# A change to a kernel

A Trainium2 kernel in Tile for eight cores. Each change is traced through the code before it is run; then its result is given, and at the end why.

## The reference

~~~python
import numpy as np
import jax
import jax.numpy as jnp
def _softmax(x, axis=-1):
    return jax.nn.softmax(x, axis=axis)
def _gelu(x):
    return jax.nn.gelu(x, approximate=True)
def _silu(x):
    return jax.nn.silu(x)
def _sigmoid(x):
    return jax.nn.sigmoid(x)
def _layernorm(x, axis=-1, eps=1e-05):
    m = jnp.mean(x, axis=axis, keepdims=True)
    v = jnp.var(x, axis=axis, keepdims=True)
    return (x - m) / jnp.sqrt(v + eps)
def _scatter_add(tgt, idx, src, axis=0):
    return tgt.at[idx].add(src)
def _segment_sum(src, seg, n):
    return jax.ops.segment_sum(src, seg, n)
kernel_name = 'mk_seq_preln_d1_jaxref_r4_24ad5a'
def setup_float32(seed: int=0):
    np.random.seed(seed)
    _w = jnp.asarray
    def _L0_attn_setup():
        import jax, jax.numpy as jnp
        import numpy as np
        import math
        DIM = 256
        NUM_HEADS = 16
        HEAD_DIM = DIM // NUM_HEADS
        MAX_BIAS = 8.0
        SCALE = HEAD_DIM ** (-0.5)
        def _alibi_slopes(n):
            def pow2(n):
                start = 2.0 ** (-2.0 ** (-(math.log2(n) - 3)))
                return [start * start ** i for i in range(n)]
            if math.log2(n).is_integer():
                return pow2(n)
            c = 2 ** math.floor(math.log2(n))
            return pow2(c) + _alibi_slopes(2 * c)[0::2][:n - c]
        def _rotate_half(t):
            t1, t2 = jnp.split(t, 2, axis=-1)
            return jnp.concatenate([-t2, t1], axis=-1)
        key = jax.random.key(0)
        k1, k2, k3, k4 = jax.random.split(key, 4)
        B, N, C = (2, 512, DIM)
        x = jax.random.normal(k1, (B, N, C), dtype=jnp.float32)
        qkv_w = jax.random.normal(k2, (3 * C, C), dtype=jnp.float32) * C ** (-0.5)
        proj_w = jax.random.normal(k3, (C, C), dtype=jnp.float32) * C ** (-0.5)
        proj_b = jax.random.normal(k4, (C,), dtype=jnp.float32) * 0.01
        slopes = jnp.asarray(np.array(_alibi_slopes(NUM_HEADS), dtype=np.float32))
        return {'x': x, 'qkv_w': qkv_w, 'proj_w': proj_w, 'proj_b': proj_b, 'slopes': slopes}
    _L0_attn_in = _L0_attn_setup()
    def _L0_ffn_setup():
        import jax, jax.numpy as jnp
        import numpy as np
        key = jax.random.key(0)
        k1, k2, k3, k4, k5 = jax.random.split(key, 5)
        d_in, d_out, r = (256, 256, 32)
        x = jax.random.normal(k1, (8, 2048, d_in), dtype=jnp.float32)
        W = jax.random.normal(k2, (d_out, d_in), dtype=jnp.float32) * (1.0 / np.sqrt(d_in))
        b = jax.random.normal(k3, (d_out,), dtype=jnp.float32) * 0.01
        V_r = jax.random.normal(k4, (d_in, r), dtype=jnp.float32) * (1.0 / np.sqrt(d_in))
        C = jax.random.normal(k5, (d_out, r), dtype=jnp.float32) * (1.0 / np.sqrt(r))
        return {'x': x, 'W': W, 'b': b, 'V_r': V_r, 'C': C}
    _L0_ffn_in = _L0_ffn_setup()
    _d = {'L0_attn_x': _L0_attn_in['x'], 'L0_attn_qkv_w': _L0_attn_in['qkv_w'], 'L0_attn_proj_w': _L0_attn_in['proj_w'], 'L0_attn_proj_b': _L0_attn_in['proj_b'], 'L0_attn_slopes': _L0_attn_in['slopes'], 'L0_ffn_W': _L0_ffn_in['W'], 'L0_ffn_b': _L0_ffn_in['b'], 'L0_ffn_V_r': _L0_ffn_in['V_r'], 'L0_ffn_C': _L0_ffn_in['C']}
    _x0 = _d['L0_attn_x']
    _d['L0_attn_x'] = jax.random.normal(jax.random.fold_in(jax.random.key(0), 1), (32, 512, 256), dtype=_x0.dtype)
    del _x0
    return _d
def reference_float32(L0_attn_x, L0_attn_qkv_w, L0_attn_proj_w, L0_attn_proj_b, L0_attn_slopes, L0_ffn_W, L0_ffn_b, L0_ffn_V_r, L0_ffn_C):
    def _L0_attn_ref(x, qkv_w, proj_w, proj_b, slopes):
        import jax, jax.numpy as jnp
        import numpy as np
        import math
        DIM = 256
        NUM_HEADS = 16
        HEAD_DIM = DIM // NUM_HEADS
        MAX_BIAS = 8.0
        SCALE = HEAD_DIM ** (-0.5)
        def _alibi_slopes(n):
            def pow2(n):
                start = 2.0 ** (-2.0 ** (-(math.log2(n) - 3)))
                return [start * start ** i for i in range(n)]
            if math.log2(n).is_integer():
                return pow2(n)
            c = 2 ** math.floor(math.log2(n))
            return pow2(c) + _alibi_slopes(2 * c)[0::2][:n - c]
        def _rotate_half(t):
            t1, t2 = jnp.split(t, 2, axis=-1)
            return jnp.concatenate([-t2, t1], axis=-1)
        B, N, C = x.shape
        H, D = (NUM_HEADS, HEAD_DIM)
        qkv = (x @ qkv_w.T).reshape(B, N, 3, H, D).transpose(2, 0, 3, 1, 4)
        q, k, v = (qkv[0], qkv[1], qkv[2])
        inv_freq = 1.0 / 10000.0 ** (jnp.arange(0, D, 2, dtype=jnp.float32) / D)
        freqs = jnp.arange(N, dtype=jnp.float32)[:, None] * inv_freq[None, :]
        sin = jnp.tile(jnp.sin(freqs), (1, 2))
        cos = jnp.tile(jnp.cos(freqs), (1, 2))
        q = q * cos + _rotate_half(q) * sin
        k = k * cos + _rotate_half(k) * sin
        attn = jnp.einsum('bhqd,bhkd->bhqk', q, k) * SCALE
        pos = jnp.arange(N, dtype=jnp.float32)
        diff = pos[None, :] - pos[:, None]
        diff = jnp.where(diff > 0, 0.0, diff)
        alibi = diff[None, :, :] * slopes[:, None, None] * MAX_BIAS
        attn = attn + alibi[None]
        w = jax.nn.softmax(attn, axis=-1)
        out = jnp.einsum('bhqk,bhkd->bhqd', w, v)
        out = out.transpose(0, 2, 1, 3).reshape(B, N, C)
        return out @ proj_w.T + proj_b
    def _L0_ffn_ref(x, W, b, V_r, C):
        import jax, jax.numpy as jnp
        import numpy as np
        base = jnp.einsum('bsd,od->bso', x, W) + b
        correction = jnp.einsum('bsr,or->bso', jnp.einsum('bsd,dr->bsr', x, V_r), C)
        return base + correction
    x = L0_attn_x
    x = x + _L0_attn_ref(_layernorm(x, axis=-1), L0_attn_qkv_w, L0_attn_proj_w, L0_attn_proj_b, L0_attn_slopes)
    x = x + _L0_ffn_ref(_layernorm(x, axis=-1), L0_ffn_W, L0_ffn_b, L0_ffn_V_r, L0_ffn_C)
    return x
_drawn_inputs = setup_float32
def setup_float32(seed=0):
    import zlib
    import numpy as np
    out = dict(_drawn_inputs(seed))
    spreads = {}
    factors = {'L0_attn_proj_b': 6.307, 'L0_ffn_b': 8.0}
    for name, (base, spread) in spreads.items():
        noise = np.random.default_rng([zlib.crc32(name.encode()), seed]).standard_normal(out[name].shape)
        drawn = base * np.exp(spread * noise) if base else spread * noise
        out[name] = jnp.asarray(drawn.astype(out[name].dtype))
    for name, factor in factors.items():
        out[name] = (out[name] * factor).astype(out[name].dtype)
    return out
def setup_inputs():
    return {k: jnp.asarray(v).astype(jnp.bfloat16) for k, v in setup_float32(0).items()}
def reference(**inputs):
    out = reference_float32(**{k: v.astype(jnp.float32) for k, v in inputs.items()})
    return jax.tree.map(lambda v: v.astype(jnp.bfloat16), out)
~~~

## The kernel

This version passes the check below.

~~~python
import numpy as np
import ml_dtypes
from contextlib import ExitStack
import concourse.bass as bass
import concourse.tile as tile
from concourse import mybir
F32 = mybir.dt.float32
BF16 = mybir.dt.bfloat16
ALU = mybir.AluOpType
ACTF = mybir.ActivationFunctionType
ET = mybir.EngineType
NB = 4
H = 16
D = 16
C = 256
S = 512
NBLK = 4
G = 4
P = 128
RING = 48
EPS = 1e-5
NU = NB * G * 16
NT = (NU + 2) // 3
SHIFT = 6.0
DIAG = 66.0
RC_MIN = 1e-35
RC_MAX = 1e4
G_MAX = 19.0
N_OK = NB * G * NBLK * 4 + G
FORCE_SLOW = False
def input_shard_spec():
    return {"L0_attn_x": (("core_a", "core_b", "hbm"), None, None)}
def _trig_table():
    inv_freq = 1.0 / 10000.0 ** (np.arange(0, D, 2, dtype=np.float32) / D)
    freqs = np.arange(S, dtype=np.float32)[:, None] * inv_freq[None, :].astype(np.float32)
    cos = np.tile(np.cos(freqs), (1, 2))
    sin = np.sin(freqs)
    trig = np.concatenate([cos, -sin, sin], axis=1).astype(np.float32)
    trig = trig.reshape(NBLK, P, 32).transpose(1, 0, 2).reshape(P, -1)
    k = np.arange(P, dtype=np.float32)
    m = np.minimum(k[:, None] - k[None, :], 0.0)
    return np.ascontiguousarray(np.concatenate([trig, m], axis=1).astype(np.float32))
def _feature_table():
    tok = np.arange(S)
    qb = tok // P
    rel = (tok % P).astype(np.float32)
    f = np.zeros((S, 2, 32), np.float32)
    for kb in range(3):
        after = (qb > kb).astype(np.float32)
        here = (qb == kb).astype(np.float32)
        f[:, 0, 16 + kb] = -after
        f[:, 1, 16 + kb] = here * (P - rel)
        f[:, 0, 19 + kb] = -after * rel
        f[:, 1, 19 + kb] = here
        f[:, 0, 22 + kb] = -after * P * (qb - kb - 1)
        f[:, 1, 22 + kb] = here
    for kb in range(4):
        here = (qb == kb).astype(np.float32)
        f[:, 0, 25 + kb] = here
        f[:, 1, 25 + kb] = -4.0 * DIAG * here
    t = np.broadcast_to(f.reshape(NBLK, P, 2, 1, 32), (NBLK, P, 2, 4, 32))
    t = t.transpose(1, 0, 2, 3, 4).reshape(P, -1)
    return np.ascontiguousarray(t).astype(ml_dtypes.bfloat16)
def kernel(tc: tile.TileContext, ins: dict, outs: list) -> None:
    nc = tc.nc
    with ExitStack() as es:
        _build(tc, nc, ins, outs[0], es)
def _build(tc, nc, ins, out_d, es):
    x_d = ins["L0_attn_x"]
    groups = [list(range(8))]
    cpool = es.enter_context(tc.tile_pool(name="const", bufs=1))
    xpool = es.enter_context(tc.tile_pool(name="xp", bufs=3))
    wpool = es.enter_context(tc.tile_pool(name="work", bufs=2))
    spool = es.enter_context(tc.tile_pool(name="spsum", bufs=2, space=bass.MemoryType.PSUM))
    mpool = es.enter_context(tc.tile_pool(name="mpsum", bufs=2, space=bass.MemoryType.PSUM))
    ident_d = nc.inline_tensor(np.eye(P, dtype=np.float32).astype(ml_dtypes.bfloat16), name="ident_c")
    mask_d = nc.inline_tensor(np.kron(np.eye(8), np.ones((16, 16))).astype(ml_dtypes.bfloat16), name="mask_c")
    trig_d = nc.inline_tensor(_trig_table(), name="trig_c")
    feat_d = nc.inline_tensor(_feature_table(), name="feat_c")
    x_t = {}
    def load_x(b):
        x_t[b] = xpool.tile([P, NBLK, C], BF16, name="x_t")
        nc.sync.dma_start(out=x_t[b][:], in_=x_d[b].rearrange("(k p) c -> p k c", p=P))
    load_x(0)
    ident = cpool.tile([P, P], BF16, name="ident")
    nc.scalar.dma_start(out=ident[:], in_=ident_d[:])
    wq_nat = cpool.tile([P, 6, C], BF16, name="wq_nat")
    wq_v = ins["L0_attn_qkv_w"].rearrange("(j p) c -> p j c", p=P)
    nc.scalar.dma_start(out=wq_nat[:], in_=wq_v)
    trig = cpool.tile([P, NBLK * 32 + P], F32, name="trig")
    nc.sync.dma_start(out=trig[:], in_=trig_d[:])
    sl = cpool.tile([P, H], BF16, name="sl")
    nc.sync.dma_start(out=sl[:], in_=ins["L0_attn_slopes"][:].partition_broadcast(P))
    qk_tok = []
    for g in range(G):
        t = cpool.tile([P, NBLK, 2, 4, 32], BF16, name=f"qk_tok{g}")
        nc.sync.dma_start(out=t[:].rearrange("p a b c d -> p (a b c d)"), in_=feat_d[:])
        qk_tok.append(t)
    pw_nat = cpool.tile([P, 2, C], BF16, name="pw_nat")
    nc.sync.dma_start(out=pw_nat[:], in_=ins["L0_attn_proj_w"].rearrange("(j p) c -> p j c", p=P))
    fw_nat = cpool.tile([P, 2, C], BF16, name="fw_nat")
    nc.sync.dma_start(out=fw_nat[:], in_=ins["L0_ffn_W"].rearrange("(j p) c -> p j c", p=P))
    vc_nat = cpool.tile([P, 2, 2, 32], BF16, name="vc_nat")
    nc.sync.dma_start(out=vc_nat[:, 0], in_=ins["L0_ffn_V_r"].rearrange("(j p) r -> p j r", p=P))
    nc.sync.dma_start(out=vc_nat[:, 1], in_=ins["L0_ffn_C"].rearrange("(j p) r -> p j r", p=P))
    hmask = cpool.tile([P, P], BF16, name="hmask")
    nc.sync.dma_start(out=hmask[:], in_=mask_d[:])
    brow = cpool.tile([P, 2, C], BF16, name="brow")
    one0 = cpool.tile([P, P], BF16, name="one0")
    ones = cpool.tile([P, 1], BF16, name="ones")
    nc.gpsimd.memset(ones[:], 1.0)
    neghalf = cpool.tile([P, NBLK], F32, name="neghalf")
    nc.gpsimd.memset(neghalf[:], -0.5)
    v_aug = [cpool.tile([P, NBLK, H, 32], BF16, name=f"v_aug{i}") for i in range(2)]
    p_ring = cpool.tile([P, RING, S], BF16, name="p_ring")
    e_t = cpool.tile([P, H, P], BF16, name="e_t")
    a_t = cpool.tile([P, H], F32, name="a_t")
    a4 = cpool.tile([P, H], BF16, name="a4")
    wT = cpool.tile([P, 2, 3 * C], BF16, name="wT")
    pT = cpool.tile([P, 2, C], BF16, name="pT")
    fT = cpool.tile([P, 2, C], BF16, name="fT")
    warm = cpool.tile([P, 1], F32, name="warm")
    shift = cpool.tile([P, 1], F32, name="shift")
    nc.gpsimd.memset(shift[:], -SHIFT)
    diag_c = cpool.tile([P, 1], F32, name="diag_c")
    nc.gpsimd.memset(diag_c[:], DIAG)
    rc_all = cpool.tile([P, NB, G, NBLK, 4], F32, name="rc_all")
    cnt = cpool.tile([P, 3], F32, name="cnt")
    tv = trig[:, 0 : NBLK * 32].rearrange("p (k t) -> p k t", k=NBLK)
    mtab = trig[:, NBLK * 32 : NBLK * 32 + P]
    def bank_bf(w=1024):
        return mpool.tile([P, w], BF16, name="ps_bf", tag="m")
    def bank_f():
        return mpool.tile([P, 512], F32, name="ps_f", tag="m")
    lnt = {}
    def ln_stats(key, src):
        st = wpool.tile([P, NBLK, 6], F32, name="st")
        mv = wpool.tile([P, NBLK, 2], F32, name="mv")
        ve = wpool.tile([P, NBLK], F32, name="ve")
        rs = wpool.tile([P, NBLK], F32, name="rs")
        n = src.shape[1]
        for k in range(n):
            nc.vector.bn_stats(out=st[:, k, :], in_=src[:, k, :])
        for k in range(n):
            nc.vector.bn_aggr(out=mv[:, k, :], in_=st[:, k, :])
        nc.vector.tensor_scalar(out=ve[:, 0:n], in0=mv[:, 0:n, 1], scalar1=EPS, scalar2=None, op0=ALU.add)
        nc.gpsimd.tensor_tensor(out=rs[:, 0:n], in0=ve[:, 0:n], in1=neghalf[:, 0:n], op=ALU.pow)
        lnt[key] = (mv, rs)
    def ln_norm(key, src, dst):
        mv, rs = lnt.pop(key)
        for k in range(src.shape[1]):
            nc.vector.tensor_scalar(out=dst[:, k, :], in0=src[:, k, :], scalar1=mv[:, k, 0:1],
                                    scalar2=rs[:, k : k + 1], op0=ALU.subtract, op1=ALU.mult)
    def transpose_tok(src, dst):
        n = src.shape[1]
        ps = bank_bf()
        for k in range(n):
            for cc in range(2):
                o = (cc * n + k) * P
                nc.tensor.transpose(ps[:, o : o + P], src[:, k, cc * P : (cc + 1) * P], ident[:])
        nc.vector.tensor_copy(dst[:], ps[:, 0 : 2 * n * P].rearrange("p (a b) -> p a b", a=2))
    xn_t, xT, qkT, o_tok = {}, {}, {}, {}
    def A1_stats(b):
        ln_stats(("x", b), x_t[b])
    def A1_norm(b):
        xn_t[b] = wpool.tile([P, NBLK, C], BF16, name="xn")
        ln_norm(("x", b), x_t[b], xn_t[b])
    def A2(b):
        xT[b] = wpool.tile([P, 2, S], BF16, name="xT")
        transpose_tok(xn_t.pop(b), xT[b])
    def A3(b, g):
        ps = bank_f()
        for k in range(NBLK):
            for cc in range(2):
                nc.tensor.matmul(ps[:, k * P : (k + 1) * P], lhsT=xT[b][:, cc, k * P : (k + 1) * P],
                                 rhs=wT[:, cc, g * P : (g + 1) * P], start=cc == 0, stop=cc == 1)
        pv = ps[:].rearrange("p (k h d) -> p k h d", k=NBLK, d=D)
        t1 = wpool.tile([P, NBLK, 8, D], BF16, name="t1")
        t2 = wpool.tile([P, NBLK, 8, D], BF16, name="t2")
        nc.vector.tensor_tensor(out=t1[:], in0=pv, in1=tv[:, :, 0:16].unsqueeze(2).to_broadcast([P, NBLK, 8, D]),
                                op=ALU.mult)
        nc.vector.tensor_tensor(out=t2[:, :, :, 0:8], in0=pv[:, :, :, 8:16],
                                in1=tv[:, :, 16:24].unsqueeze(2).to_broadcast([P, NBLK, 8, 8]), op=ALU.mult)
        nc.vector.tensor_tensor(out=t2[:, :, :, 8:16], in0=pv[:, :, :, 0:8],
                                in1=tv[:, :, 24:32].unsqueeze(2).to_broadcast([P, NBLK, 8, 8]), op=ALU.mult)
        nc.vector.tensor_tensor(out=qk_tok[g][:].rearrange("p k w r e -> p k (w r) e")[:, :, :, 0:16],
                                in0=t1[:], in1=t2[:], op=ALU.add)
    def A4(b, half):
        ps = bank_f()
        for kk in range(2):
            k = half * 2 + kk
            for cc in range(2):
                nc.tensor.matmul(ps[:, kk * C : (kk + 1) * C], lhsT=xT[b][:, cc, k * P : (k + 1) * P],
                                 rhs=wT[:, cc, 512:768], start=cc == 0, stop=cc == 1)
        nc.vector.tensor_copy(v_aug[b % 2][:, half * 2 : half * 2 + 2, :, 0:16],
                              ps[:].rearrange("p (k h d) -> p k h d", k=2, d=D))
    def A5(b, g):
        ps = bank_bf()
        for w in range(2):
            for k in range(NBLK):
                o = w * S + k * P
                nc.tensor.transpose(ps[:, o : o + P], qk_tok[g][:, k, w].rearrange("p r e -> p (r e)"), ident[:])
        qkT[b, g] = wpool.tile([P, 2, S], BF16, name="qkT", bufs=6)
        nc.vector.tensor_copy(qkT[b, g][:], ps[:].rearrange("p (a b) -> p a b", a=2))
    units = []
    where = {}
    for b in range(NB):
        if b < NB - 1:
            for g in range(G):
                for kb in range(NBLK):
                    for r in range(4):
                        for qb in range(NBLK):
                            where[b, g, r, kb, qb] = (len(units), qb * P)
                        units.append((b, g, r, [(kb, 0, S)]))
        else:
            for qh in range(2):
                for g in range(G):
                    for j in (qh, 1 - qh):
                        for r in range(4):
                            for i in range(2):
                                for q in range(2):
                                    where[b, g, r, 2 * j + i, 2 * qh + q] = (len(units), i * 256 + q * P)
                            units.append((b, g, r, [(2 * j, qh * 256, 256), (2 * j + 1, qh * 256, 256)]))
    diag_at = {}
    def qk_triple(t):
        u0 = 3 * t
        n = min(3, NU - u0)
        ps = spool.tile([P, 3, S], F32, name="ps_s")
        for i in range(n):
            b, g, r, segs = units[u0 + i]
            kt = qkT[b, g]
            o = 0
            for kb, q0, qn in segs:
                nc.tensor.matmul(ps[:, i, o : o + qn], lhsT=kt[32 * r : 32 * r + 32, 1, kb * P : (kb + 1) * P],
                                 rhs=kt[32 * r : 32 * r + 32, 0, q0 : q0 + qn], start=True, stop=True)
                o += qn
        s0 = u0 % RING
        nc.scalar.activation(out=p_ring[:, s0 : s0 + n, :], in_=ps[:, 0:n, :], func=ACTF.Exp, scale=0.25,
                             bias=shift[:])
        for i in range(n):
            u = u0 + i
            if u % 4 == 3:
                diag_at.setdefault(t + 2, []).append(u - 3)
    def diag(u):
        b, g, r, segs = units[u]
        s = u % RING
        ev = e_t[:, 4 * g : 4 * g + 4, :]
        if len(segs) == 1:
            kb = segs[0][0]
            blk = p_ring[:, s : s + 4, kb * P : (kb + 1) * P]
            nc.gpsimd.tensor_tensor(out=blk, in0=blk, in1=ev, op=ALU.mult)
        elif segs[0][0] * P == segs[0][1]:
            for o in (0, 384):
                blk = p_ring[:, s : s + 4, o : o + P]
                nc.gpsimd.tensor_tensor(out=blk, in0=blk, in1=ev, op=ALU.mult)
    avb = {}
    def AV(b, g, qbs, key):
        if key not in avb:
            avb[key] = mpool.tile([P, NBLK, 4, 32], F32, name="ps_o", tag="m")
        ps = avb[key]
        for qb in qbs:
            for r in range(4):
                for kb in range(NBLK):
                    u, o = where[b, g, r, kb, qb]
                    nc.tensor.matmul(ps[:, qb, r, :], lhsT=p_ring[:, u % RING, o : o + P],
                                     rhs=v_aug[b % 2][:, kb, 4 * g + r, :], start=kb == 0, stop=kb == NBLK - 1)
    def AVn(b, g, q0, qn, key):
        ps = avb.pop(key)
        rc = rc_all[:, b, g, q0 : q0 + qn, :]
        nc.vector.reciprocal(rc, ps[:, q0 : q0 + qn, :, 16])
        ot = o_tok[b, q0]
        nc.vector.tensor_tensor(
            out=ot[:, :, 64 * g : 64 * g + 64].rearrange("p k (r d) -> p k r d", d=D),
            in0=ps[:, q0 : q0 + qn, :, 0:16], in1=rc.unsqueeze(3).to_broadcast([P, qn, 4, D]), op=ALU.mult)
    oT, y_t, hn_t, hT, mine = {}, {}, {}, {}, {}
    def C_ot(b, q0, qn):
        oT[b, q0] = wpool.tile([P, 2, qn * P], BF16, name=f"oT{qn}")
        transpose_tok(o_tok.pop((b, q0)), oT[b, q0])
    def proj_half(src, wt, bias, res, dst, dst0):
        ps = bank_f()
        for kk in range(2):
            k = dst0 + kk
            o = kk * C
            nc.tensor.matmul(ps[:, o : o + C], lhsT=one0[:], rhs=brow[:, bias, :], start=True, stop=False)
            for cc in range(2):
                nc.tensor.matmul(ps[:, o : o + C], lhsT=src[:, cc, k * P : (k + 1) * P], rhs=wt[:, cc, :],
                                 start=False, stop=cc == 1)
        nc.vector.tensor_tensor(out=dst[:, dst0 : dst0 + 2, :], in0=ps[:].rearrange("p (k c) -> p k c", k=2),
                                in1=res, op=ALU.add)
    def C_proj(b, q0, qn, half):
        if half == 0:
            y_t[b, q0] = wpool.tile([P, qn, C], F32, name=f"y{qn}")
        proj_half(oT[b, q0], pT, 0, x_t[b][:, q0 + 2 * half : q0 + 2 * half + 2, :], y_t[b, q0], 2 * half)
    def C_stats(b, q0):
        ln_stats(("y", b, q0), y_t[b, q0])
    def C_norm(b, q0, qn):
        hn_t[b, q0] = wpool.tile([P, qn, C], BF16, name=f"hn{qn}")
        ln_norm(("y", b, q0), y_t[b, q0], hn_t[b, q0])
    def C_ht(b, q0, qn):
        hT[b, q0] = wpool.tile([P, 2, qn * P], BF16, name=f"hT{qn}")
        transpose_tok(hn_t.pop((b, q0)), hT[b, q0])
    def C_ffn(b, q0, qn, half, extra=0):
        if half == 0:
            mine[b, q0] = wpool.tile([P, qn * C + extra], BF16, name=f"mine{qn}")
        proj_half(hT[b, q0], fT, 1, y_t[b, q0][:, 2 * half : 2 * half + 2, :],
                  mine[b, q0][:, 0 : qn * C].rearrange("p (k c) -> p k c", c=C), 2 * half)
    def C_send(b, q0, qn, extra=0):
        ev = wpool.tile([P, 8, qn * C + extra], BF16, name=f"ev{qn}", bufs=1 if qn == 4 else 2)
        with tc.collective(replica_groups=groups, shared_outs=[ev[:]], sems=1) as cc_:
            (recv,) = cc_.sems
            inc = cc_.remote_dma_broadcast_einops(ev[:], mine[b, q0][:], remote_sem=recv, repeat="R p f -> S p R f")
            cc_.wait_inc(recv, inc, acquire=[ev[:]])
        for r in range(8):
            nc.sync.dma_start(out=out_d[r * NB + b, q0 * P : (q0 + qn) * P].rearrange("(k p) c -> p k c", p=P),
                              in_=ev[:, r, 0 : qn * C].rearrange("p (k c) -> p k c", c=C))
        return ev
    CHK0 = (NB - 1) * G * NBLK * 4
    def chk(rc, col):
        n = rc.free_size()
        m1 = wpool.tile([P, n], F32, name=f"m1_{n}")
        m2 = wpool.tile([P, n], F32, name=f"m2_{n}")
        nc.vector.tensor_scalar(out=m1[:], in0=rc, scalar1=RC_MAX, scalar2=None, op0=ALU.is_le)
        nc.vector.scalar_tensor_tensor(out=m2[:], in0=rc, scalar=RC_MIN, in1=m1[:], op0=ALU.is_ge, op1=ALU.mult,
                                       accum_out=cnt[:, col : col + 1])
    def chk_early():
        chk(rc_all[:, 0 : NB - 1].rearrange("p b g k r -> p (b g k r)"), 0)
        nc.vector.tensor_tensor(out=cnt[:, 0:1], in0=cnt[:, 0:1], in1=cnt[:, 2:3], op=ALU.add)
    def chk_late():
        chk(rc_all[:, NB - 1].rearrange("p g k r -> p (g k r)"), 1)
        nc.vector.tensor_scalar(out=mine[3, 2][:, 2 * C : 2 * C + 16], in0=cnt[:, 0:1].to_broadcast([P, 16]), scalar1=cnt[:, 1:2],
                                scalar2=float(N_OK), op0=ALU.add, op1=ALU.not_equal)
    gm = cpool.tile([P, 2, G, P], BF16, name="gm")
    def g1():
        ps = bank_f()
        for g in range(G):
            for cc in range(2):
                w = wT[:, cc, g * P : (g + 1) * P]
                nc.tensor.matmul(ps[:, g * P : (g + 1) * P], lhsT=w, rhs=w, start=cc == 0, stop=cc == 1)
        nc.vector.tensor_tensor(out=gm[:, 0], in0=ps[:].rearrange("p (g e) -> p g e", g=G),
                                in1=hmask[:].unsqueeze(1).to_broadcast([P, G, P]), op=ALU.mult)
    def g_sq():
        ps = bank_f()
        for g in range(G):
            nc.tensor.matmul(ps[:, g * P : (g + 1) * P], lhsT=gm[:, 0, g], rhs=gm[:, 0, g], start=True, stop=True)
        nc.vector.tensor_copy(gm[:, 1], ps[:].rearrange("p (g e) -> p g e", g=G))
    def g_chk():
        ps = bank_f()
        for g in range(G):
            nc.tensor.matmul(ps[:, g * P : (g + 1) * P], lhsT=gm[:, 1, g], rhs=gm[:, 1, g], start=True, stop=True)
        gs = wpool.tile([P, G], F32, name="gs")
        nc.vector.tensor_reduce(out=gs[:], in_=ps[:].rearrange("p (g e) -> p g e", g=G), op=ALU.add,
                                axis=mybir.AxisListType.X, apply_absolute_value=True)
        gc = wpool.tile([P, G], F32, name="gc")
        nc.vector.tensor_scalar(out=gc[:], in0=gs[:], scalar1=G_MAX, scalar2=None, op0=ALU.is_le)
        nc.vector.reduce_sum(cnt[:, 2:3], gc[:], axis=mybir.AxisListType.X)
    def flag_of(ev):
        tot = wpool.tile([P, 1], F32, name="tot")
        totb = wpool.tile([P, 1], BF16, name="totb")
        nc.vector.reduce_sum(tot[:], ev[:, :, 2 * C], axis=mybir.AxisListType.X)
        nc.vector.tensor_scalar(out=totb[:], in0=tot[:], scalar1=0.0, scalar2=None,
                                op0=ALU.not_equal)
        ps = bank_f()
        nc.tensor.matmul(ps[0:1, 0:1], lhsT=totb[:], rhs=ones[:], start=True, stop=True)
        fl = wpool.tile([1, 1], mybir.dt.int32, name="fl")
        nc.vector.tensor_scalar(out=fl[:], in0=ps[0:1, 0:1], scalar1=-1.0 if FORCE_SLOW else 0.5, scalar2=None,
                                op0=ALU.is_ge)
        return fl
    def slow_path():
        mb = wpool.tile([P, P], BF16, name="mb", bufs=1)
        mN = wpool.tile([P, P], F32, name="mN", bufs=1)
        a32 = wpool.tile([P, H], F32, name="a32", bufs=1)
        nc.vector.tensor_copy(mb[:], mtab)
        nc.vector.tensor_scalar(out=a32[:], in0=sl[:], scalar1=32.0, scalar2=None, op0=ALU.mult)
        ps = bank_bf()
        nc.tensor.transpose(ps[:, 0:P], mb[:], ident[:])
        nc.vector.tensor_copy(mN[:], ps[:, 0:P])
        for b in range(NB):
            load_x(b)
            A1_stats(b)
            A1_norm(b)
            A2(b)
            A4(b, 0)
            A4(b, 1)
            o_tok[b, 0] = wpool.tile([P, NBLK, C], BF16, name="o_tok4")
            for g in range(G):
                A3(b, g)
                A5(b, g)
                kt = qkT[b, g]
                po = bank_f()
                pov = po[:].rearrange("p (k r e) -> p k r e", k=NBLK, r=4)
                for qb in range(NBLK):
                    for r in range(4):
                        h = 4 * g + r
                        sp = spool.tile([P, 3, S], F32, name="ps_s")
                        nc.tensor.matmul(sp[:, 0, :], lhsT=kt[32 * r : 32 * r + 32, 0, qb * P : (qb + 1) * P],
                                         rhs=kt[32 * r : 32 * r + 32, 1, :], start=True, stop=True)
                        ss = wpool.tile([P, S], F32, name="ss")
                        nc.vector.tensor_copy(ss[:], sp[:, 0, :])
                        dg = slice(qb * P, (qb + 1) * P)
                        nc.vector.scalar_tensor_tensor(out=ss[:, dg], in0=mN[:], scalar=a32[:, h : h + 1],
                                                       in1=ss[:, dg], op0=ALU.mult, op1=ALU.add)
                        mx = wpool.tile([P, 1], F32, name="mx")
                        nc.vector.reduce_max(mx[:], ss[:], axis=mybir.AxisListType.X)
                        nc.vector.tensor_scalar(out=mx[:], in0=mx[:], scalar1=-0.25, scalar2=None, op0=ALU.mult)
                        pr = wpool.tile([P, S], BF16, name="pr")
                        nc.scalar.activation(out=pr[:], in_=ss[:], func=ACTF.Exp, scale=0.25, bias=mx[:])
                        pt = bank_bf()
                        for kb in range(NBLK):
                            nc.tensor.transpose(pt[:, kb * P : (kb + 1) * P], pr[:, kb * P : (kb + 1) * P], ident[:])
                        prT = wpool.tile([P, S], BF16, name="prT")
                        nc.vector.tensor_copy(prT[:], pt[:, 0:S])
                        for kb in range(NBLK):
                            nc.tensor.matmul(pov[:, qb, r, :], lhsT=prT[:, kb * P : (kb + 1) * P],
                                             rhs=v_aug[b % 2][:, kb, h, :], start=kb == 0, stop=kb == NBLK - 1)
                avb[b, g] = pov
                AVn(b, g, 0, NBLK, (b, g))
            C_ot(b, 0, 4)
            C_proj(b, 0, 4, 0)
            C_proj(b, 0, 4, 1)
            C_stats(b, 0)
            C_norm(b, 0, 4)
            C_ht(b, 0, 4)
            C_ffn(b, 0, 4, 0)
            C_ffn(b, 0, 4, 1)
            C_send(b, 0, 4)
    def w_qkv(cc):
        ps = bank_bf()
        for j in range(6):
            nc.tensor.transpose(ps[:, j * P : (j + 1) * P], wq_nat[:, j, cc * P : (cc + 1) * P], ident[:])
        eng = nc.vector.tensor_copy if cc == 0 else nc.scalar.copy
        wv = wT[:, cc, 0:512].rearrange("p (g w e) -> p w g e", g=G, w=2)
        eng(wv, ps[:, 0:512].rearrange("p (w g e) -> p w g e", w=2, g=G))
        eng(wT[:, cc, 512:768], ps[:, 512:768])
    def w_proj():
        ps = bank_bf()
        for cc in range(2):
            for j in range(2):
                o = cc * C + j * P
                nc.tensor.transpose(ps[:, o : o + P], pw_nat[:, j, cc * P : (cc + 1) * P], ident[:])
        nc.vector.tensor_copy(pT[:], ps[:, 0:512].rearrange("p (a b) -> p a b", a=2))
    vcT = cpool.tile([32, 2, C], BF16, name="vcT")
    def w_vc():
        ps = bank_bf()
        for w in range(2):
            for j in range(2):
                o = w * C + j * P
                nc.tensor.transpose(ps[0:32, o : o + P], vc_nat[:, w, j, :], ident[:])
        nc.vector.tensor_copy(vcT[:], ps[0:32, 0:512].rearrange("p (a b) -> p a b", a=2))
    def w_ffn():
        ps = bank_f()
        for cc in range(2):
            for j in range(2):
                o = cc * C + j * P
                nc.tensor.matmul(ps[:, o : o + P], lhsT=fw_nat[:, j, cc * P : (cc + 1) * P], rhs=ident[:],
                                 start=True, stop=False)
                nc.tensor.matmul(ps[:, o : o + P], lhsT=vcT[:, 0, cc * P : (cc + 1) * P],
                                 rhs=vcT[:, 1, j * P : (j + 1) * P], start=False, stop=True)
        nc.vector.tensor_copy(fT[:], ps[:].rearrange("p (a b) -> p a b", a=2))
    def feat_scale(g, eng):
        av = a4[:, 4 * g : 4 * g + 4].unsqueeze(1).unsqueeze(3)
        tq = qk_tok[g][:, :, 0, :, 16:19]
        tk = qk_tok[g][:, :, 1, :, 19:25]
        eng.tensor_tensor(out=tq, in0=tq, in1=av.to_broadcast([P, NBLK, 4, 3]), op=ALU.mult)
        eng.tensor_tensor(out=tk, in0=tk, in1=av.to_broadcast([P, NBLK, 4, 6]), op=ALU.mult)
    with tc.manual_schedule(engines={ET.PE, ET.DVE, ET.Pool, ET.Activation}):
        nc.vector.memset(warm[:], 0.0)
        nc.scalar.activation(out=warm[:], in_=warm[:], func=ACTF.Exp)
        w_qkv(0)
        w_qkv(1)
        A1_stats(0)
        nc.vector.tensor_scalar(out=a_t[:], in0=sl[:], scalar1=8.0, scalar2=None, op0=ALU.mult)
        nc.vector.tensor_scalar(out=a4[:], in0=sl[:], scalar1=32.0, scalar2=None, op0=ALU.mult)
        feat_scale(0, nc.gpsimd)
        for i in range(2):
            nc.gpsimd.memset(v_aug[i][:], 0.0)
            nc.gpsimd.memset(v_aug[i][:, :, :, 16:17], 1.0)
            feat_scale(i + 1, nc.gpsimd)
        feat_scale(3, nc.gpsimd)
        nc.gpsimd.memset(brow[:], 0.0)
        nc.gpsimd.memset(one0[:], 0.0)
        nc.gpsimd.memset(one0[0:1, :], 1.0)
        nc.sync.dma_start(out=brow[0:1, 0, :], in_=ins["L0_attn_proj_b"][:].unsqueeze(0))
        nc.sync.dma_start(out=brow[0:1, 1, :], in_=ins["L0_ffn_b"][:].unsqueeze(0))
        A1_norm(0)
        A2(0)
        A3(0, 0)
        for h in range(H):
            nc.scalar.activation(out=e_t[:, h, :], in_=mtab, func=ACTF.Exp, scale=a_t[:, h : h + 1],
                                 bias=diag_c[:])
        A5(0, 0)
        for b in range(1, NB):
            load_x(b) if b < 3 else None
        plan = {}
        def at(t, fn, *a):
            plan.setdefault(int(t), []).append((fn, a))
        def new_o(b, q0, qn):
            o_tok[b, q0] = wpool.tile([P, qn, C], BF16, name=f"o_tok{qn}")
        tb = [64 * b / 3 for b in range(NB + 1)]
        at(0, A4, 0, 0)
        at(1, A4, 0, 1)
        at(2, A3, 0, 1)
        at(3, A5, 0, 1)
        at(5, A3, 0, 2)
        at(6, A5, 0, 2)
        at(6, w_proj)
        at(7, w_vc)
        at(10, A3, 0, 3)
        at(11, A5, 0, 3)
        at(11, w_ffn)
        for b in range(NB):
            t0 = tb[b]
            if b < NB - 1:
                for g in range(G):
                    tl = (b * 64 + g * 16 + 15) // 3
                    if g == 0:
                        at(tl + 3, new_o, b, 0, NBLK)
                    at(tl + 3, AV, b, g, (0, 1), (b, g))
                    at(tl + 4, AV, b, g, (2, 3), (b, g))
                    at(tl + 4, AVn, b, g, 0, NBLK, (b, g))
            else:
                for qh in range(2):
                    for g in range(G):
                        tl = (b * 64 + qh * 32 + g * 8 + 7) // 3
                        if g == 0:
                            at(tl + 3, new_o, b, 2 * qh, 2)
                        at(tl + 3, AV, b, g, (2 * qh, 2 * qh + 1), (b, g, qh))
                        at(tl + 3, AVn, b, g, 2 * qh, 2, (b, g, qh))
            if b < NB - 1:
                n = b + 1
                if n == 3:
                    at(t0, load_x, 3)
                at(t0 + 1, A1_stats, n)
                at(t0 + 3, A1_norm, n)
                at(t0 + 4, A2, n)
                at(t0 + 7, A4, n, 0)
                at(t0 + 10, A4, n, 1)
                at(t0 + 12, A3, n, 0)
                at(t0 + 15, A5, n, 0)
                at(t0 + 16, A3, n, 1)
                at(t0 + 18, A5, n, 1)
                at(t0 + 22, A3, n, 2)
                at(t0 + 23, A5, n, 2)
                at(t0 + 27, A3, n, 3)
                at(t0 + 28, A5, n, 3)
            if b > 0:
                p = b - 1
                at(t0 + 5, C_ot, p, 0, 4)
                at(t0 + 6, C_proj, p, 0, 4, 0)
                at(t0 + 7, C_proj, p, 0, 4, 1)
                at(t0 + 8, C_stats, p, 0)
                at(t0 + 10, C_norm, p, 0, 4)
                at(t0 + 11, C_ht, p, 0, 4)
                at(t0 + 13, C_ffn, p, 0, 4, 0)
                at(t0 + 14, C_ffn, p, 0, 4, 1)
                at(t0 + 15, C_send, p, 0, 4)
        t = tb[3] + 64 / 6 + 5
        at(t, C_ot, 3, 0, 2)
        at(t + 1, C_proj, 3, 0, 2, 0)
        at(t + 1, C_stats, 3, 0)
        at(t + 3, C_norm, 3, 0, 2)
        at(t + 3, C_ht, 3, 0, 2)
        at(t + 4, C_ffn, 3, 0, 2, 0)
        at(t + 5, C_send, 3, 0, 2)
        e = NT + 6
        at(e, C_ot, 3, 2, 2)
        at(e, C_proj, 3, 2, 2, 0)
        at(e, C_stats, 3, 2)
        at(e, C_norm, 3, 2, 2)
        at(e, C_ht, 3, 2, 2)
        at(e, C_ffn, 3, 2, 2, 0, 16)
        at(e, chk_late)
        at(tb[3] + 12, chk_early)
        at(36, g1)
        at(37, g_sq)
        at(38, g_chk)
        for t in range(max(max(plan), NT) + 4):
            if t < NT:
                qk_triple(t)
            for u in diag_at.pop(t, []):
                diag(u)
            for fn, a in plan.pop(t, []):
                fn(*a)
        evl = C_send(3, 2, 2, 16)
        fl = flag_of(evl)
    bad = nc.values_load(fl[0:1, 0:1], min_val=0, max_val=1)
    with tc.If(bad > 0):
        slow_path()
~~~

## The check

Each version is built for the chip and then run in the instruction-level simulator with its race detector on. The run must end, and the outputs must be finite and agree with the reference within bounds. A version can fail by a data race, a semaphore race, a deadlock, NaN or inf, wrong values, a read of memory that it has not written, or a refusal by the build. The simulator fills memory that was never written with NaN and refuses most reads of bytes that still belong to an earlier tile. Tile gives a tile its slot at its first write; tiles of one tag take their slots in the order in which the code first writes them, while other ready work may be reordered; a deadlock over slots is found when the kernel is built.

## Change 1, to the kernel above

~~~diff
--- before.py
+++ after.py
@@ -27,7 +27,7 @@
 RC_MAX = 1e4
 G_MAX = 19.0
 N_OK = NB * G * NBLK * 4 + G
-FORCE_SLOW = False
+FORCE_SLOW = True
 def input_shard_spec():
     return {"L0_attn_x": (("core_a", "core_b", "hbm"), None, None)}
 def _trig_table():
@@ -399,6 +399,8 @@
                         dg = slice(qb * P, (qb + 1) * P)
                         nc.vector.scalar_tensor_tensor(out=ss[:, dg], in0=mN[:], scalar=a32[:, h : h + 1],
                                                        in1=ss[:, dg], op0=ALU.mult, op1=ALU.add)
+                        nc.vector.tensor_scalar(out=ss[:, dg], in0=ss[:, dg], scalar1=4.0 * DIAG, scalar2=None,
+                                                op0=ALU.add)
                         mx = wpool.tile([P, 1], F32, name="mx")
                         nc.vector.reduce_max(mx[:], ss[:], axis=mybir.AxisListType.X)
                         nc.vector.tensor_scalar(out=mx[:], in0=mx[:], scalar1=-0.25, scalar2=None, op0=ALU.mult)
~~~

### Trace

1. Hunk 1: `FORCE_SLOW` becomes True; it is read only in `flag_of`, as `scalar1` of the compare that writes `fl` from `ps[0:1, 0:1]` (tag "m"). Hunk 2: one more VectorE `tensor_scalar` in `slow_path`, in place on `ss[:, dg]`, fp32 [128, 128] in SBUF, adding `4.0 * DIAG` = 264. No new tile, tag, bank or semaphore.

2. Flag. `totb` is 0 or 1 per partition, so the matmul with `ones` gives a sum from 0 to 128. `is_ge` against -1.0 yields 1 on every core. `bad` is 1, inside `max_val=1`, and `bad > 0` holds on all eight. Every core enters the block, so the four collectives inside it find all their peers.

3. The values now come from the slow path. Does the 264 belong there? `_feature_table` sets `f[:, 0, 25 + kb] = here` and `f[:, 1, 25 + kb] = -4.0 * DIAG * here`. The slow matmul contracts all 32 rows, `kt[32 * r : 32 * r + 32, 0, ...]` against `kt[..., 1, :]`, so each diagonal block carries -264. The fast path undoes it with `e_t`, exp(a*m + 66), after a scale of 0.25. The slow path has no `e_t`, so the +264 cancels exactly that term. `feat_scale` touches only columns 16:19 and 19:25, so the term is unscaled. 264 = 256 + 8 is exact in bf16.

4. Bias on the diagonal: `mtab[k, q]` = min(k-q, 0), transposed into `mN[q, k]`, integers to -127, exact in bf16. Times `a32` = 32*slope, times 0.25, gives 8*slope*min(k-q, 0), as in the reference. Off diagonal, qb=2, kb=0: the features give -a4*((128-relk) + relq + 128*(2-0-1)) = -a4*(q-k). For qb < kb they give 0. Both agree with the reference.

5. Trips. qb=0: `dg` 0:128; qb=2: 256:384; qb=3: 384:512. Each trip adds once to a fresh `ss` filled whole by `tensor_copy`, then `reduce_max`, then Exp with bias -0.25*max. The add precedes the max, so every exponent is at most 0 and the row sum is near 1 or more. Could the subtract and add lose precision? Around 264 an fp32 step is 2^-15; negligible.

6. Neighbours of the new op on VectorE: the `scalar_tensor_tensor` writes the same slice before it, and `reduce_max` reads it after. The Trainium skill's VectorE page says the drain does not make a same-engine read-after-write safe, so a wait is needed. All three accesses name the tile `ss`, whose history Tile follows, and it emits those waits. Input and output are the same addresses, not shifted, so two-port halves do not overwrite unread data.

7. State read by the slow path after the fast one. `qk_tok` columns 16:32 survive because A3 writes only 0:16. `v_aug[..., 16]` keeps 1.0 because A4 writes 0:16, giving the denominator. `brow`, `one0`, `wT`, `pT`, `fT`, `sl` and `trig` sit in bufs=1 tiles that nothing refills. `x_t` is reloaded by `load_x(b)`; `o_tok`, `y_t`, `hn_t` and `mine` keys are re-created before use.

8. PSUM: 6 banks for `ps_s` plus 2 of tag "m". `po` holds one "m" bank through the g loop, and `pt` turns over in the other. Each `pov[:, qb, r, :]` group has disjoint columns and starts at kb=0. A `first_mm` clears bits, not data, per the PSUM page, so finished groups keep their sums if each group ends first; queue order on one tile gives that.

9. `C_send` runs four times on `ev4`, one slot. Can a peer overwrite it while it is stored? It is declared in `shared_outs` and reacquired through the collective, as in the three earlier fast sends. Output rows are written a second time; b=3 was stored as two halves through `ev2`. Those earlier stores and the new ones name the same DRAM regions of `out_d`; their order rests on Tile's write-after-write tracking and the block being a discrete unit. Nothing printed undoes either.

10. Weighing: the uncorrected -264 would have ruined the values, and the second hunk removes it. The riskiest access is the first execution of the block's collectives and rewritten output rows; `cc_.wait_inc(recv, inc, acquire=[ev[:]])` closes the reads of `ev`. A pass is expected, with a small remainder for the conditional collectives.

Verdict before the run: it passes the check (chance of passing: 83 in 100).

### Result

The version passed the check.

## Why change 1 passed

A near version gave wrong values:

~~~text
AssertionError: relative error 2.139598e-01 > 2e-2
assert 0.21395982741937825 < 0.02
~~~

From that version to this one:

~~~diff
--- before.py
+++ after.py
@@ -400,4 +400,6 @@
                         nc.vector.scalar_tensor_tensor(out=ss[:, dg], in0=mN[:], scalar=a32[:, h : h + 1],
                                                        in1=ss[:, dg], op0=ALU.mult, op1=ALU.add)
+                        nc.vector.tensor_scalar(out=ss[:, dg], in0=ss[:, dg], scalar1=4.0 * DIAG, scalar2=None,
+                                                op0=ALU.add)
                         mx = wpool.tile([P, 1], F32, name="mx")
                         nc.vector.reduce_max(mx[:], ss[:], axis=mybir.AxisListType.X)
~~~

The case turns on a constant that is encoded in one place and undone in another; the rule comes from the code. `f[:, 1, 25 + kb] = -4.0 * DIAG * here` puts -264 on each diagonal block of the scores. The fast path undoes it in `e_t`, through `bias=diag_c[:]`, since 264 times 0.25 is 66. With `FORCE_SLOW = True` every core's results come from `slow_path`, which multiplies by no `e_t`. The added `tensor_scalar` with `scalar1=4.0 * DIAG` restores the term before `reduce_max`.

The near version differs only by lacking that instruction. Its diagonal logits stay 66 too low after the scale of 0.25, so the queries of the first three blocks give almost no weight to their own block of 128 keys; in the last block, steep slopes can push the earlier keys lower still. Subtracting the row maximum keeps everything finite, and the other blocks still form a normal softmax. That fits the message, a relative error of 0.214 without NaN.

The original kernel held the same omission. Its threshold of 0.5 apparently left the branch untaken, so the fast output stood.

The collectives inside the branch find their peers because the threshold of -1.0 sends every core into it; `wait_inc` only declares a count. The later stores read `ev[:]`, which is named in `acquire=`, and so wait for it.

The trace in hindsight. The forecast was right, by the right cause. Step 3 decided it: -264 in the features, +264 in the new line, and `e_t` absent from the slow path. Steps 4 and 5 recount correctly.

Step 8 is false where it says "`po` holds one "m" bank through the g loop": `po = bank_f()` stands inside that loop, so each g takes a new one, 16 over the four values of b, each held from its first matmul to `AVn`.

Step 9 rested the order of the repeated stores to `out_d` on Tile's tracking, with no printed line for it. The result settles that doubt, and that of the collectives in the branch, for the simulator and its race detector; no chip run is shown.

To carry over. When a change makes a fallback path produce the output, list every constant folded into the shared tables and check that the fallback undoes each one itself, before its row maximum, rather than relying on a correction that only the main path applies.
